# Slot pool for the normalised, routed rows and the pacing of each batch's deferred finishing steps in the attention phase

A Trainium2 kernel in Tile, reviewed for correctness before it was run.

## The reference

~~~python
import numpy as np
import jax
import jax.numpy as jnp
def _softmax(x, axis=-1):
    return jax.nn.softmax(x, axis=axis)
def _gelu(x):
    return jax.nn.gelu(x, approximate=True)
def _silu(x):
    return jax.nn.silu(x)
def _sigmoid(x):
    return jax.nn.sigmoid(x)
def _layernorm(x, axis=-1, eps=1e-05):
    m = jnp.mean(x, axis=axis, keepdims=True)
    v = jnp.var(x, axis=axis, keepdims=True)
    return (x - m) / jnp.sqrt(v + eps)
def _scatter_add(tgt, idx, src, axis=0):
    return tgt.at[idx].add(src)
def _segment_sum(src, seg, n):
    return jax.ops.segment_sum(src, seg, n)
kernel_name = 'mk_seq_preln_d1_jaxref_r8_dd3721'
def setup_inputs(seed: int=0):
    np.random.seed(seed)
    _w = jnp.asarray
    def _L0_attn_setup():
        import jax, jax.numpy as jnp
        import numpy as np
        B, L, D_IN, D_OUT, H, WIN = (1, 256, 128, 128, 16, 64)
        D_H = D_OUT // H
        key = jax.random.key(seed)
        ks = jax.random.split(key, 5)
        s = 0.02
        return {'x': jax.random.normal(ks[0], (B, L, D_IN), dtype=jnp.float32), 'Wq': jax.random.normal(ks[1], (D_IN, D_OUT), dtype=jnp.float32) * s, 'Wk': jax.random.normal(ks[2], (D_IN, D_OUT), dtype=jnp.float32) * s, 'Wv': jax.random.normal(ks[3], (D_IN, D_OUT), dtype=jnp.float32) * s, 'Wo': jax.random.normal(ks[4], (D_OUT, D_IN), dtype=jnp.float32) * s}
    _L0_attn_in = _L0_attn_setup()
    def _L0_ffn_setup():
        import jax, jax.numpy as jnp
        import numpy as np
        TOP_K = 2
        CAPACITY_FACTOR = 1.0
        key = jax.random.key(seed)
        ks = jax.random.split(key, 4)
        sl, bs, hs, ffn, E = (256, 8, 128, 512, 8)
        x = jax.random.normal(ks[0], (sl, bs, hs), dtype=jnp.float32)
        w_router = jax.random.normal(ks[1], (hs, E), dtype=jnp.float32) * 0.02
        w1 = jax.random.normal(ks[2], (E, hs, ffn), dtype=jnp.float32) * 0.02
        w2 = jax.random.normal(ks[3], (E, ffn, hs), dtype=jnp.float32) * 0.02
        bias = jnp.zeros((1, 1, hs), dtype=jnp.float32)
        return {'x': x, 'w_router': w_router, 'w1': w1, 'w2': w2, 'bias': bias}
    _L0_ffn_in = _L0_ffn_setup()
    _d = {'L0_attn_x': _L0_attn_in['x'], 'L0_attn_Wq': _L0_attn_in['Wq'], 'L0_attn_Wk': _L0_attn_in['Wk'], 'L0_attn_Wv': _L0_attn_in['Wv'], 'L0_attn_Wo': _L0_attn_in['Wo'], 'L0_ffn_w_router': _L0_ffn_in['w_router'], 'L0_ffn_w1': _L0_ffn_in['w1'], 'L0_ffn_w2': _L0_ffn_in['w2'], 'L0_ffn_bias': _L0_ffn_in['bias']}
    _x0 = _d['L0_attn_x']
    _d['L0_attn_x'] = jax.random.normal(jax.random.fold_in(jax.random.key(seed), 1), (8, 1024, 128), dtype=_x0.dtype)
    del _x0
    return _d
def reference(L0_attn_x, L0_attn_Wq, L0_attn_Wk, L0_attn_Wv, L0_attn_Wo, L0_ffn_w_router, L0_ffn_w1, L0_ffn_w2, L0_ffn_bias):
    def _L0_attn_ref(x, Wq, Wk, Wv, Wo):
        import jax, jax.numpy as jnp
        import numpy as np
        B, L, D_IN, D_OUT, H, WIN = (1, 256, 128, 128, 16, 64)
        D_H = D_OUT // H
        Bx, Lx, _ = x.shape
        W = min(WIN, Lx)
        scale = D_H ** (-0.5)
        def split_heads(t):
            return t.reshape(Bx, Lx, H, D_H).transpose(0, 2, 1, 3)
        q = split_heads(x @ Wq)
        k = split_heads(x @ Wk)
        v = split_heads(x @ Wv)
        offsets = jnp.arange(W) - (W - 1)
        idx = jnp.arange(Lx)[:, None] + offsets[None, :]
        invalid = idx < 0
        idx = jnp.clip(idx, 0, Lx - 1)
        k_win = jnp.take(k, idx, axis=2)
        v_win = jnp.take(v, idx, axis=2)
        scores = jnp.einsum('bhld,bhlwd->bhlw', q, k_win) * scale
        scores = jnp.where(invalid[None, None, :, :], -jnp.inf, scores)
        attn = jax.nn.softmax(scores, axis=-1)
        ctx = jnp.einsum('bhlw,bhlwd->bhld', attn, v_win)
        ctx = ctx.transpose(0, 2, 1, 3).reshape(Bx, Lx, D_OUT)
        return ctx @ Wo
    def _L0_ffn_ref(x, w_router, w1, w2, bias):
        import jax, jax.numpy as jnp
        import numpy as np
        TOP_K = 2
        CAPACITY_FACTOR = 1.0
        sl, bs, hs = x.shape
        E = w_router.shape[1]
        xf = x.reshape(-1, hs)
        T = xf.shape[0]
        capacity = int(CAPACITY_FACTOR * TOP_K * T / E)
        scores = jax.nn.softmax(xf @ w_router, axis=-1)
        expert_weights, top_experts = jax.lax.top_k(scores, TOP_K)
        flat_e = top_experts.reshape(-1)
        flat_w = expert_weights.reshape(-1)
        N = flat_e.shape[0]
        order = jnp.argsort(flat_e, stable=True)
        bin_ids = flat_e[order]
        tpe = jnp.zeros((E,), jnp.int32).at[flat_e].add(1)
        starts = jnp.cumsum(tpe) - tpe
        offsets = jnp.arange(N) - starts[bin_ids]
        valid = offsets < capacity
        slot = jnp.where(valid, bin_ids * capacity + offsets, E * capacity)
        src = order // TOP_K
        xb = jnp.zeros((E * capacity + 1, hs), x.dtype).at[slot].set(xf[src])
        xb = xb[:-1].reshape(E, capacity, hs)
        h = jax.nn.gelu(jnp.einsum('ech,ehf->ecf', xb, w1))
        y = jnp.einsum('ecf,efh->ech', h, w2).reshape(E * capacity, hs)
        yv = jnp.where(valid[:, None], y[jnp.minimum(slot, E * capacity - 1)], 0.0)
        out = jnp.zeros((T, hs), x.dtype).at[src].add(flat_w[order][:, None] * yv)
        return out.reshape(sl, bs, hs) + bias
    x = L0_attn_x
    x = x + _L0_attn_ref(_layernorm(x, axis=-1), L0_attn_Wq, L0_attn_Wk, L0_attn_Wv, L0_attn_Wo)
    x = x + _L0_ffn_ref(_layernorm(x, axis=-1), L0_ffn_w_router, L0_ffn_w1, L0_ffn_w2, L0_ffn_bias)
    return x
_drawn_inputs = setup_inputs
def setup_inputs(seed=0):
    import zlib
    import numpy as np
    out = dict(_drawn_inputs(seed))
    spreads = {'L0_ffn_bias': (0.0, 0.1)}
    factors = {'L0_attn_Wq': 8.0,
     'L0_attn_Wk': 8.0,
     'L0_attn_Wv': 8.0,
     'L0_attn_Wo': 7.971,
     'L0_ffn_w_router': 5.303,
     'L0_ffn_w1': 4.756,
     'L0_ffn_w2': 4.689}
    for name, (base, spread) in spreads.items():
        noise = np.random.default_rng([zlib.crc32(name.encode()), seed]).standard_normal(out[name].shape)
        drawn = base * np.exp(spread * noise) if base else spread * noise
        out[name] = jnp.asarray(drawn.astype(out[name].dtype))
    for name, factor in factors.items():
        out[name] = (out[name] * factor).astype(out[name].dtype)
    return out
~~~

## The kernel before

This version deadlocked:

~~~text
DeadlockException: Deadlock detected!
Tile w1_2_10645 (needed by I-10647, InstDMACopy from kernel.py::80) is waiting for a slot of tag 'w1' of pool 'wpool' (bufs=2); all of that tag's slots are held by w1_0_10386, w1_1_10427.
Tile w2_2_10646 (needed by I-10648, InstDMACopy from kernel.py::81) is waiting for a slot of tag 'w2' of pool 'wpool' (bufs=2); all of that tag's slots are held by w2_0_10387, w2_1_10428.
Tile xn2_5_0_6992 (needed by I-6996, InstTensorTensor from kernel.py::249) is waiting for a slot of tag 'xn2' of pool 'a2' (bufs=2); all of that tag's slots are held by xn2_3_0_5319, xn2_4_0_6538.
Tile s_6_0_1_7321 (needed by I-7324, InstMatmult from kernel.py::356) is waiting for a slot of tag 'u' of pool 'ps_u' (bufs=3); all of that tag's slots are held by s_6_0_0_7320, t_5_6_0_7240, t_5_6_1_7241.
If the tiles on a line above must be live at the same time, raise bufs= for their tag or give some of them another tag.
  line 786, in kernel: with _tile.TileContext(nc) as tc:
~~~

~~~python
from contextlib import ExitStack
import concourse.bass as bass
import concourse.tile as tile
from concourse import mybir
from concourse.masks import make_identity
from concourse._compat import with_exitstack
F32 = mybir.dt.float32
BF16 = mybir.dt.bfloat16
I32 = mybir.dt.int32
AF = mybir.ActivationFunctionType
ALU = mybir.AluOpType
AX = mybir.AxisListType
PSUM = bass.MemoryType.PSUM
DRAM = bass.MemoryType.DRAM
P = 128
D = 128
H = 16
DH = D // H
WIN = 64
E = 8
TOP_K = 2
FFN = 512
W = D + 4
EPS = 1e-5
NEG = -1.0e30
NQ = 4
PE_, DVE_, ACT_, POOL_ = (
    mybir.EngineType.PE, mybir.EngineType.DVE, mybir.EngineType.Activation,
    mybir.EngineType.Pool,
)
def bc(ap, n):
    return ap.unsqueeze(2).to_broadcast([ap.shape[0], ap.shape[1], n])
def bc_mid(ap, n):
    return ap.unsqueeze(1).to_broadcast([ap.shape[0], n, ap.shape[1]])
def run(steps, n=None):
    while n is None or n > 0:
        if next(steps, steps) is steps:
            break
        n = None if n is None else n - 1
@with_exitstack
def kernel_body(
    ctx: ExitStack,
    tc: tile.TileContext,
    x: bass.AP,
    wq: bass.AP,
    wk: bass.AP,
    wv: bass.AP,
    wo: bass.AP,
    w_router: bass.AP,
    w1: bass.AP,
    w2: bass.AP,
    bias: bass.AP,
    out: bass.AP,
):
    nc = tc.nc
    B, L, _ = x.shape
    NJ = L // P
    NT = B * NJ
    T = B * L
    CAP = TOP_K * T // E
    NSLOT = E * CAP
    NS = CAP // P
    NW = 2 * NJ
    LP = L + WIN
    HALF = L // 2
    KB = WIN + 32
    SCALE = DH ** -0.5
    const = ctx.enter_context(tc.tile_pool(name="const", bufs=1))
    big = ctx.enter_context(tc.tile_pool(name="big", bufs=1))
    wpool = ctx.enter_context(tc.tile_pool(name="wpool", bufs=2))
    dram = ctx.enter_context(tc.tile_pool(name="dram", bufs=1, space=DRAM))
    xb = dram.tile([NSLOT, W], F32, tag="xb", name="xb")
    acc = dram.tile([T + CAP, D], F32, tag="acc", name="acc")
    def apart(put, group):
        tc.declare_no_dep(put.ins, group=group, reason="no two of them write one row")
        tc.add_to_no_dep_group(group, put.ins)
    def load_w(e):
        w1_sb = wpool.tile([P, FFN], F32, tag="w1", name=f"w1_{e}")
        w2_sb = wpool.tile([P, FFN // P, D], F32, tag="w2", name=f"w2_{e}")
        nc.sync.dma_start(out=w1_sb, in_=w1[e])
        nc.sync.dma_start(out=w2_sb, in_=w2[e].rearrange("(c p) d -> p c d", p=P))
        return w1_sb, w2_sb
    ident = const.tile([P, P], F32, tag="ident", name="ident")
    with ExitStack() as ph:
        c1 = ph.enter_context(tc.tile_pool(name="c1", bufs=1))
        xr = ph.enter_context(tc.tile_pool(name="xr", bufs=5))
        a1 = ph.enter_context(tc.tile_pool(name="a1", bufs=1))
        a2 = ph.enter_context(tc.tile_pool(name="a2", bufs=2))
        a3 = ph.enter_context(tc.tile_pool(name="a3", bufs=3))
        ps_u = ph.enter_context(tc.tile_pool(name="ps_u", bufs=3, space=PSUM))
        ps_t = ph.enter_context(tc.tile_pool(name="ps_t", bufs=2, space=PSUM))
        ph.enter_context(tc.manual_schedule(engines={PE_, DVE_, ACT_, POOL_}))
        xrow = {}
        def load_x(b):
            if b < B:
                xrow[b] = xr.tile([P, NJ, D], F32, tag="x", name=f"x_{b}")
                x_b = x[b].rearrange("(j p) d -> p j d", p=P)
                for half in (slice(0, 4), slice(4, 8)) if b == 0 else (slice(0, 8),):
                    nc.sync.dma_start(out=xrow[b][:, half], in_=x_b[:, half])
        load_x(0)
        wq_in = c1.tile([P, D], F32, tag="wqi", name="wq_in")
        wk_in = c1.tile([P, D], F32, tag="wki", name="wk_in")
        wv_sb = c1.tile([P, D], F32, tag="wv", name="wv_sb")
        wo_sb = c1.tile([P, D], F32, tag="wo", name="wo_sb")
        wr_sb = c1.tile([P, E], F32, tag="wr", name="wr_sb")
        bias_sb = c1.tile([P, D], F32, tag="bias", name="bias_sb")
        for t_sb, t_in in (
            (wq_in, wq), (wk_in, wk), (wv_sb, wv), (wo_sb, wo), (wr_sb, w_router)
        ):
            nc.scalar.dma_start(out=t_sb, in_=t_in)
        nc.scalar.dma_start(
            out=bias_sb, in_=bias.rearrange("a b d -> (a b) d").to_broadcast([P, D])
        )
        make_identity(nc, ident)
        m32 = c1.tile([32, 4 * P + 2 * KB], F32, tag="m32", name="m32")
        ms_32 = m32[:, 0:KB]
        mt_32 = m32[:, KB : KB + 2 * P].rearrange("p (a k) -> p a k", a=2)
        mtf_32 = m32[:, KB + 2 * P : KB + 4 * P].rearrange("p (a k) -> p a k", a=2)
        pad_32 = m32[:, KB + 4 * P :]
        nc.gpsimd.memset(m32, 0.0)
        def select(t, cmp, base, pattern, mult):
            nc.gpsimd.affine_select(
                out=t, in_=t, compare_op=cmp, fill=NEG, base=base,
                pattern=pattern, channel_multiplier=mult,
            )
        select(ms_32, ALU.is_ge, -1, [[1, KB]], -1)
        select(ms_32, ALU.is_ge, WIN, [[-1, KB]], 1)
        for t in (mt_32, mtf_32):
            select(t, ALU.is_ge, -1, [[-32, 2], [1, P]], -1)
            select(t, ALU.is_ge, WIN, [[32, 2], [-1, P]], 1)
        select(mtf_32, ALU.is_ge, -WIN, [[0, 2], [1, P]], 0)
        select(pad_32, ALU.is_ge, -WIN, [[1, KB]], 32)
        i32s = c1.tile([P, 32], F32, tag="i32s", name="i32s")
        nc.vector.tensor_reduce(
            out=i32s, in_=ident.rearrange("p (g q) -> p q g", g=4), axis=AX.X, op=ALU.add
        )
        i32 = c1.tile([P, 8, 32], BF16, tag="i32", name="i32")
        nc.vector.tensor_copy(i32, bc_mid(i32s, 8))
        i32f = c1.tile([32, 4, 32], F32, tag="i32f", name="i32f")
        nc.vector.tensor_copy(i32f, bc_mid(i32s[0:32], 4))
        selr = c1.tile([P, 4], F32, tag="selr", name="selr")
        nc.vector.tensor_tensor(selr, i32s[:, 0:4], i32s[:, 4:8], ALU.add)
        nc.vector.tensor_tensor(selr, selr, i32s[:, 8:12], ALU.add)
        sel = c1.tile([P, 4, P], BF16, tag="sel", name="sel")
        nc.vector.tensor_scalar(sel, bc(selr, P), -1.0, None, ALU.mult)
        ident_b = c1.tile([P, P], BF16, tag="identb", name="ident_b")
        nc.vector.tensor_copy(ident_b, ident)
        padq = c1.tile([P, 4, 32], BF16, tag="padq", name="padq")
        nc.vector.tensor_copy(padq, bc(i32s[:, 0:4], 32))
        ms = c1.tile([P, 4, KB], BF16, tag="ms", name="ms")
        mt = c1.tile([P, 2, 2, P], BF16, tag="mt", name="mt")
        padk = c1.tile([P, 4, KB], BF16, tag="padk", name="padk")
        def masks():
            pmk = ps_u.tile([P, 2, 512], F32, tag="u", name="pmk")
            rep = i32f.rearrange("p n q -> p (n q)")
            nc.tensor.matmul(pmk[:, 0, :], lhsT=rep, rhs=m32[:, 0:512], start=True, stop=True)
            nc.tensor.matmul(
                pmk[:, 1, 0 : 2 * KB], lhsT=rep, rhs=m32[:, 512:], start=True, stop=True
            )
            mall = pmk.rearrange("p a k -> p (a k)")
            nc.vector.tensor_copy(ms, bc_mid(mall[:, 0:KB], 4))
            nc.vector.tensor_copy(
                mt.rearrange("p f a k -> p (f a k)"), mall[:, KB : KB + 4 * P]
            )
            nc.vector.tensor_copy(padk, bc_mid(mall[:, KB + 4 * P : 2 * KB + 4 * P], 4))
        wq_sb = c1.tile([P, D], F32, tag="wq", name="wq_sb")
        wk_sb = c1.tile([P, D], F32, tag="wk", name="wk_sb")
        for t_sb, t_in in ((wq_sb, wq_in), (wk_sb, wk_in)):
            nc.scalar.copy(
                t_sb.rearrange("p (g d r) -> p g d r", g=NQ, r=4),
                t_in.rearrange("p (g r d) -> p g d r", g=NQ, r=4),
            )
        lt = c1.tile([P, P], F32, tag="lt", name="lt")
        ones = c1.tile([P, P], F32, tag="ones", name="ones")
        rev = c1.tile([P, E], F32, tag="rev", name="rev")
        first_slot = c1.tile([P, E], F32, tag="fs", name="first_slot")
        tok = c1.tile([P, NT], F32, tag="tok", name="tok")
        zeros = c1.tile([P, NS, W], F32, tag="zeros", name="zeros")
        cnt = [
            c1.tile([P, NJ + 1, E], F32, tag=f"cnt{i}", name=f"cnt{i}") for i in range(2)
        ]
        last_cnt = None
        def late_constants():
            nc.gpsimd.memset(lt, 1.0)
            nc.gpsimd.affine_select(
                out=lt, in_=lt, compare_op=ALU.is_gt, fill=0.0, base=0,
                pattern=[[1, P]], channel_multiplier=-1,
            )
            nc.gpsimd.memset(ones, 1.0)
            for e in range(E):
                nc.gpsimd.memset(rev[:, e : e + 1], float(E - e))
                nc.gpsimd.memset(first_slot[:, e : e + 1], float(e * CAP))
            tok_i = c1.tile([P, NT], I32, tag="toki", name="tok_i")
            nc.gpsimd.iota(tok_i, pattern=[[P, NT]], base=0, channel_multiplier=1)
            nc.gpsimd.tensor_copy(tok, tok_i)
            nc.gpsimd.memset(zeros, 0.0)
            slot_i = c1.tile([P, NS], I32, tag="sloti", name="slot_i")
            nc.gpsimd.iota(slot_i, pattern=[[1, NS]], base=T, channel_multiplier=NS)
            nc.gpsimd.tensor_copy(zeros[:, :, W - 1], slot_i)
            nc.gpsimd.memset(cnt[1][:, NJ, :], 0.0)
        def clear_xb(e):
            nc.scalar.dma_start(
                out=xb[e * CAP : (e + 1) * CAP, :].rearrange("(p n) d -> p n d", p=P), in_=zeros
            )
        kt_b, kbd_b, qbd_b, xnt_b, mx_b = [], [], [], [], []
        for i in range(2):
            xnt_b.append(a1.tile([P, LP], F32, tag=f"xnt{i}", name=f"xnt{i}"))
            kt_b.append(a1.tile([P, LP], F32, tag=f"kt{i}", name=f"kt{i}"))
            kbd_b.append(a1.tile([P, 4, HALF + WIN], F32, tag=f"kbd{i}", name=f"kbd{i}"))
            qbd_b.append(a1.tile([P, 4, HALF], F32, tag=f"qbd{i}", name=f"qbd{i}"))
            mx_b.append(a1.tile([P, NQ, 32], F32, tag=f"mx{i}", name=f"mx{i}"))
            nc.gpsimd.memset(xnt_b[i][:, 0:WIN], 0.0)
            nc.gpsimd.memset(kt_b[i][:, 0:WIN], 0.0)
        vbd_b = [
            a1.tile([P, 4, NQ, 4, 32], F32, tag=f"vbd{k}", name=f"vbd{k}") for k in range(4)
        ]
        obd = a1.tile([P, 4, 32], F32, tag="obd", name="obd")
        nc.gpsimd.memset(obd, 0.0)
        for r in range(4):
            nc.gpsimd.memset(obd[:, r, DH * r : DH * (r + 1)], 1.0)
        def constant_parts(i):
            nc.gpsimd.memset(kbd_b[i], 0.0)
            nc.gpsimd.memset(qbd_b[i], 0.0)
            nc.gpsimd.memset(mx_b[i], 0.0)
            nc.gpsimd.memset(vbd_b[2 * i], 0.0)
            nc.gpsimd.memset(vbd_b[2 * i + 1], 0.0)
        def inv_sqrt(v, name, on):
            y = a2.tile(list(v.shape), F32, tag=f"ln_y{v.shape[1]}", name=f"y_{name}")
            t = a2.tile(list(v.shape), F32, tag=f"ln_t{v.shape[1]}", name=f"t_{name}")
            yi = y.bitcast(I32)
            nc.vector.tensor_scalar(yi, v.bitcast(I32), 1, None, ALU.logical_shift_right)
            nc.vector.tensor_scalar(yi, yi, -1, 0x5F3759DF, ALU.mult, ALU.add)
            on.tensor_scalar(v, v, -0.5, None, ALU.mult)
            for i in range(3):
                on.tensor_tensor(t, y, y, ALU.mult)
                on.tensor_tensor(t, t, v, ALU.mult)
                if on is nc.vector:
                    on.scalar_tensor_tensor(
                        v if i == 2 else y, t, 1.5, y, op0=ALU.add, op1=ALU.mult
                    )
                else:
                    on.tensor_scalar(t, t, 1.5, None, ALU.add)
                    on.tensor_tensor(v if i == 2 else y, t, y, ALU.mult)
        def center(src, dst, name, on):
            n = src.shape[1]
            s = a2.tile([P, n], F32, tag=f"ln_s{n}", name=f"s_{name}")
            nc.vector.tensor_reduce(out=s, in_=src, axis=AX.X, op=ALU.add)
            nc.vector.tensor_scalar(s, s, 1.0 / D, None, ALU.mult)
            on.tensor_tensor(dst, src, bc(s, D), ALU.subtract)
        def squares(rows, r, name):
            sq = a1.tile([P, D], F32, tag="ln_sq", name=f"sq_{name}")
            for j in range(rows.shape[1]):
                nc.scalar.activation(sq, rows[:, j], AF.Square, accum_out=r[:, j : j + 1])
        def scale(r, name, on, *parts):
            nc.vector.tensor_scalar(r, r, 1.0 / D, EPS, ALU.mult, ALU.add)
            inv_sqrt(r, name, on)
            for rows, cols in parts:
                on.tensor_tensor(rows, rows, bc(r[:, cols], D), ALU.mult)
        def layernorm(src, dst, name, on):
            n = src.shape[1]
            center(src, dst, name, on)
            yield
            r = a2.tile([P, n], F32, tag=f"ln_r{n}", name=f"r_{name}")
            squares(dst, r, name)
            yield
            scale(r, name, on, (dst, slice(0, n)))
        def transpose_tiles(src, dst, name, copy=nc.vector.tensor_copy):
            n = src.shape[1]
            pt = ps_t.tile([P, 4, P], F32, tag="pt", name=f"tp_{name}")
            for k in range(n):
                nc.tensor.transpose(pt[:, k, :], src[:, k, :], ident)
            copy(dst, pt[:, 0:n].rearrange("p k t -> p (k t)"))
        xns, qts, units, ctxs = {}, {}, {}, {}
        pairs = {}
        def normalise(b):
            xn = xns[b] = a2.tile([P, NJ, D], F32, tag="xn", name=f"xn_{b}")
            if b < 3:
                yield from layernorm(xrow[b], xn, f"a{b}", nc.gpsimd)
            else:
                center(xrow[b], xn, f"a{b}", nc.gpsimd)
                yield
                pairs[b - 3] = a2.tile([P, 2 * NJ], F32, tag="ln_rr", name=f"rr_{b}")
                squares(xn, pairs[b - 3][:, NJ:], f"a{b}")
            yield
        def normalise_half(b, i):
            if i == 0:
                xns[b] = a2.tile([P, NJ, D], F32, tag="xn", name=f"xn_{b}")
            half = slice(4 * i, 4 * i + 4)
            yield from layernorm(xrow[b][:, half], xns[b][:, half], f"a{b}_{i}", nc.vector)
            yield
        def turn(b, i):
            transpose_tiles(
                xns[b][:, 4 * i : 4 * i + 4],
                xnt_b[b % 2][:, WIN + i * HALF : WIN + (i + 1) * HALF], f"x{b}_{i}",
                nc.scalar.copy if b else nc.vector.tensor_copy,
            )
        def queries_keys(b, i):
            if i == 0:
                qts[b] = a2.tile([P, L], F32, tag="qt", name=f"qt_{b}")
            xnt, qt, kt = xnt_b[b % 2], qts[b], kt_b[b % 2]
            cols = slice(i * HALF, (i + 1) * HALF)
            pcols = slice(WIN + i * HALF, WIN + (i + 1) * HALF)
            pq = ps_t.tile([P, 512], F32, tag="pt", name=f"pq_{b}_{i}")
            nc.tensor.matmul(pq, lhsT=wq_sb, rhs=xnt[:, pcols], start=True, stop=True)
            nc.scalar.mul(qt[:, cols], pq, SCALE)
            pk = ps_t.tile([P, 512], F32, tag="pt", name=f"pk_{b}_{i}")
            nc.tensor.matmul(pk, lhsT=wk_sb, rhs=xnt[:, pcols], start=True, stop=True)
            nc.vector.tensor_copy(kt[:, pcols], pk)
        def diagonal(vbd):
            return bass.AP(
                tensor=vbd.tensor, offset=vbd.offset,
                ap=[list(vbd.ap[0]), list(vbd.ap[1]), [32 + DH, 4], [1, DH]],
            )
        def values(b, i):
            xnt = xnt_b[b % 2]
            pv = ps_t.tile([P, 4, D], F32, tag="pt", name=f"pv_{b}_{i}")
            for k in range(4):
                w0 = (4 * i + k) * 64
                nc.tensor.matmul(
                    pv[:, k, :], lhsT=xnt[:, w0 : w0 + P], rhs=wv_sb, start=True, stop=True
                )
            vbd = vbd_b[i].rearrange("p k g r c -> p (k g) (r c)")
            nc.scalar.copy(
                diagonal(vbd), pv.rearrange("p k (g r d) -> p (k g) r d", g=NQ, r=4)
            )
        def steps_of(*calls):
            for call, *args in calls:
                call(*args)
                yield
        def prepare(b):
            return steps_of(
                (turn, b, 0), (turn, b, 1), (queries_keys, b, 0), (queries_keys, b, 1),
                *((values, b, i) for i in range(4)),
            )
        def spread(b, i):
            qt, kt, qbd, kbd = qts[b], kt_b[b % 2], qbd_b[i], kbd_b[i]
            for r in range(4):
                nc.sync.dma_start(
                    out=qbd[r::4, r, :], in_=qt[r::4, i * HALF : (i + 1) * HALF]
                )
                nc.sync.dma_start(
                    out=kbd[r::4, r, :], in_=kt[r::4, i * HALF : (i + 1) * HALF + WIN]
                )
        def quad(g):
            return slice(32 * g, 32 * (g + 1))
        def upper(mx):
            return mx.rearrange("p g c -> p (g c)").bitcast(BF16)[:, 1::2]
        def scores(b, j):
            c0 = (j % 4) * P
            qt, kbd, mx = qts[b], kbd_b[j // 4], mx_b[j % 2]
            for u in range(2):
                units[u] = ps_u.tile([P, 2, 512], F32, tag="u", name=f"s_{b}_{j}_{u}")
            def place(g, qs):
                return units[g // 2][qs, g % 2, 0 : 4 * KB].rearrange("p (r k) -> p r k", r=4)
            for g in range(NQ):
                nc.tensor.matmul(
                    place(g, slice(0, P)),
                    lhsT=i32[quad(g), 0:4, :].rearrange("p n q -> p (n q)"), rhs=ms[quad(g)],
                    start=True, stop=False, skip_group_check=True, tile_position=(32 * g, 0),
                )
            if j == 0:
                for g in range(NQ):
                    nc.tensor.matmul(
                        place(g, slice(0, P)),
                        lhsT=padq[quad(g)].rearrange("p n q -> p (n q)"), rhs=padk[quad(g)],
                        start=False, stop=False, skip_group_check=True,
                        tile_position=(32 * g, 0),
                    )
            for blk in range(4):
                for g in range(NQ):
                    q0 = j * P + 32 * blk
                    nc.tensor.matmul(
                        place(g, slice(32 * blk, 32 * (blk + 1))),
                        lhsT=qt[quad(g), q0 : q0 + 32],
                        rhs=kbd[quad(g), :, c0 + 32 * blk : c0 + 32 * blk + KB],
                        start=False, stop=True, skip_group_check=True,
                        tile_position=(32 * g, 32 * blk),
                    )
            for u in range(2):
                nc.vector.tensor_reduce(
                    out=mx[:, 2 * u : 2 * u + 2, 0:4],
                    in_=units[u][:, :, 0 : 4 * KB].rearrange("p g (r k) -> p g r k", r=4),
                    axis=AX.X, op=ALU.max,
                )
            top = upper(mx).rearrange("p (g c) -> p g c", g=NQ)
            for k in range(2):
                part = slice(4 * k, 4 * k + 4)
                nc.vector.tensor_tensor(
                    mx[:, :, 4 * k + 4 : 4 * k + 8], mx[:, :, part], top[:, :, part], ALU.subtract
                )
        def turn_max(b, j):
            pm = ps_t.tile([P, P], BF16, tag="pt", name=f"pm_{b}_{j}")
            nc.tensor.transpose(pm, upper(mx_b[j % 2]), ident_b)
            mxt = a2.tile([P, 2, 64], BF16, tag="mxt", name=f"mxt_{b}_{j}")
            nc.scalar.copy(mxt.rearrange("p w q -> p (w q)"), pm)
            return mxt
        def probs(b, j, mxt):
            kt, qbd = kt_b[b % 2], qbd_b[j // 4]
            pr = a2.tile([P, NQ, 2, 4, 64], F32, tag="pr", name=f"pr_{b}_{j}")
            for u in range(2):
                units[u] = ps_u.tile([P, 2, 2, 4, 64], F32, tag="u", name=f"t_{b}_{j}_{u}")
            for hq in range(2):
                for g in range(NQ):
                    to = units[g // 2][:, g % 2, :, :, 32 * hq : 32 * (hq + 1)]
                    if j:
                        nc.tensor.matmul(
                            to, lhsT=mt[quad(g), 0, hq, :],
                            rhs=i32[quad(g)].rearrange("p (w r) q -> p w r q", w=2),
                            start=hq == 0, stop=False, skip_group_check=True,
                            tile_position=(32 * g, 0),
                        )
                        continue
                    for w in range(2):
                        nc.tensor.matmul(
                            to[:, w], lhsT=mt[quad(g), 1 - w, hq, :], rhs=i32[quad(g), 0:4],
                            start=hq == 0 and w == 0, stop=False, skip_group_check=True,
                            tile_position=(32 * g, 0),
                        )
            for w in range(2):
                q0 = j * P + 64 * w
                c0 = q0 % HALF
                for g in range(NQ):
                    nc.tensor.matmul(
                        units[g // 2][:, g % 2, w], lhsT=kt[quad(g), q0 : q0 + P],
                        rhs=qbd[quad(g), :, c0 : c0 + 64],
                        start=False, stop=False, skip_group_check=True,
                        tile_position=(32 * g, 0),
                    )
            for r in range(4):
                for g in range(NQ):
                    nc.tensor.matmul(
                        units[g // 2][:, g % 2, :, r, :], lhsT=sel[quad(g), r, :],
                        rhs=mxt[quad(g)], start=False, stop=True, skip_group_check=True,
                        tile_position=(32 * g, 0),
                    )
            for u in range(2):
                nc.scalar.activation(pr[:, 2 * u : 2 * u + 2], units[u], AF.Exp)
            return pr
        def attend(b, j, pr, ctT):
            vbd = vbd_b[j // 2]
            av = ps_t.tile([P, 2, P], F32, tag="pt", name=f"av_{b}_{j}")
            for w in range(2):
                for r in range(4):
                    for g in range(NQ):
                        nc.tensor.matmul(
                            av[quad(g), 0, 64 * w : 64 * (w + 1)],
                            lhsT=vbd[:, 2 * (j % 2) + w, g, r, :], rhs=pr[:, g, w, r, :],
                            start=r == 0, stop=r == 3,
                            skip_group_check=True, tile_position=(0, 32 * g),
                        )
            for r in range(4):
                for g in range(NQ):
                    nc.tensor.matmul(
                        av[quad(g), 1, :], lhsT=obd[:, r, :], rhs=pr[:, g, :, r, :],
                        start=r == 0, stop=r == 3,
                        skip_group_check=True, tile_position=(0, 32 * g),
                    )
            rd = a3.tile([P, P], F32, tag="rd", name=f"rd_{b}_{j}")
            nc.vector.reciprocal(rd, av[:, 1])
            nc.vector.tensor_tensor(ctT[:, j * P : (j + 1) * P], av[:, 0], rd, ALU.mult)
        pieces, whole = [0], {}
        def finish(b, j0, j1, last=False):
            nonlocal last_cnt
            n, name = j1 - j0, f"{b}_{j0}"
            fours = [(i, min(4, n - i)) for i in range(0, n, 4)]
            ctT, rows = ctxs[b][:, j0 * P : j1 * P], xrow[b][:, j0:j1]
            tiles = slice(b * NJ + j0, b * NJ + j1)
            def small(tag, *shape, dtype=F32):
                if last:
                    return a1.tile(
                        [P, n, *shape], dtype, tag=f"{tag}_{j0}", name=f"{tag}_{name}"
                    )
                if (tag, b) not in whole:
                    whole[tag, b] = a2.tile(
                        [P, NJ, *shape], dtype, tag=tag, name=f"{tag}_{name}"
                    )
                return whole[tag, b][:, j0:j1]
            on = nc.vector if last else nc.gpsimd
            for i, m in fours:
                po = ps_t.tile([P, 4, D], F32, tag="pt", name=f"po_{name}_{i}")
                for k in range(m):
                    nc.tensor.matmul(
                        po[:, k, :], lhsT=ctT[:, (i + k) * P : (i + k + 1) * P],
                        rhs=wo_sb, start=True, stop=True,
                    )
                nc.vector.tensor_tensor(rows[:, i : i + m], po[:, 0:m], rows[:, i : i + m], ALU.add)
                yield
            xe2 = small("xn2", W)
            xn2 = xe2[:, :, 0:D]
            if n == NJ:
                center(rows, xn2, f"f{name}", on)
                yield
                r = pairs.pop(b)
                squares(xn2, r[:, 0:NJ], f"f{name}")
                yield
                scale(r, f"f{name}", on, (xn2, slice(0, NJ)), (xns[b + 3], slice(NJ, 2 * NJ)))
            else:
                yield from layernorm(rows, xn2, f"f{name}", on)
            nc.gpsimd.tensor_copy(xe2[:, :, D + 3], tok[:, tiles])
            yield
            xT2 = a1.tile(
                [P, n * P], F32, tag=f"xT2_{j0}" if last else f"xT2_{n}", name=f"xT2_{name}"
            )
            for i, m in fours:
                transpose_tiles(xn2[:, i : i + m], xT2[:, i * P : (i + m) * P], f"r{name}_{i}")
                yield
            def keep():
                t0 = b * L + j0 * P
                nc.sync.dma_start(
                    out=acc[t0 : t0 + n * P, :].rearrange("(j p) d -> p j d", p=P), in_=rows
                )
            plg = ps_t.tile([P, NJ, E], F32, tag="pt", name=f"plg_{name}")[:, 0:n]
            for j in range(n):
                nc.tensor.matmul(
                    plg[:, j, :], lhsT=xT2[:, j * P : (j + 1) * P], rhs=wr_sb,
                    start=True, stop=True,
                )
            lmx = small("lmx")
            nc.vector.tensor_reduce(out=lmx, in_=plg, axis=AX.X, op=ALU.max)
            pe = small("pe", E)
            nc.vector.tensor_tensor(pe, plg, bc(lmx, E), ALU.subtract)
            nc.scalar.activation(pe, pe, AF.Exp)
            yield
            if not last:
                nc.gpsimd.tensor_tensor(rows, rows, bc_mid(bias_sb, n), ALU.add)
                keep()
            lsum = small("lsum")
            nc.vector.tensor_reduce(out=lsum, in_=pe, axis=AX.X, op=ALU.add)
            nc.vector.reciprocal(lsum, lsum)
            nc.vector.tensor_tensor(pe, pe, bc(lsum, E), ALU.mult)
            hot = []
            for k in range(TOP_K):
                top = xe2[:, :, D + k]
                nc.vector.tensor_reduce(out=top, in_=pe, axis=AX.X, op=ALU.max)
                rk = small(f"rk{k}", E)
                nc.vector.tensor_tensor(rk, pe, bc(top, E), ALU.is_equal)
                nc.vector.tensor_tensor(rk, rk, bc_mid(rev, n), ALU.mult)
                r1 = xe2[:, :, D + 2] if k == 0 else small("r1")
                nc.vector.tensor_reduce(out=r1, in_=rk, axis=AX.X, op=ALU.max)
                oh = small(f"oh{k}", E)
                nc.vector.tensor_tensor(oh, rk, bc(r1, E), ALU.is_equal)
                hot.append(oh)
                if k == 0:
                    nc.vector.scalar_tensor_tensor(
                        pe, oh, -2.0, pe, op0=ALU.mult, op1=ALU.add
                    )
                    if not last:
                        yield
            both = small("both", E)
            nc.vector.tensor_tensor(both, hot[0], hot[1], ALU.add)
            if not last:
                yield
            both_f = both.rearrange("p j e -> p (j e)")
            pc = ps_t.tile([P, 2, NJ * E], F32, tag="pt", name=f"pc_{name}")
            for i, by in enumerate((lt, ones)):
                nc.tensor.matmul(pc[:, i, 0 : n * E], lhsT=by, rhs=both_f, start=True, stop=True)
            yield
            earlier, total = (
                pc[:, i, 0 : n * E].rearrange("p (j e) -> p j e", e=E) for i in range(2)
            )
            cn, before = cnt[pieces[0] % 2], last_cnt
            pieces[0] += 1
            if before is None:
                before = cnt[1][:, NJ, :]
            nc.vector.tensor_copy(cn[:, 0, :], before)
            for j in range(n):
                nc.vector.tensor_tensor(cn[:, j + 1, :], total[:, j, :], cn[:, j, :], ALU.add)
            last_cnt = cn[:, n, :]
            if not last:
                yield
            pos = small("pos", E)
            nc.vector.tensor_tensor(pos, earlier, cn[:, 0:n, :], ALU.add)
            over = small("over", E)
            nc.vector.tensor_scalar(over, pos, float(CAP), float(4 * NSLOT), ALU.is_ge, ALU.mult)
            nc.vector.tensor_tensor(pos, pos, over, ALU.add)
            nc.vector.tensor_tensor(pos, pos, bc_mid(first_slot, n), ALU.add)
            slots = []
            if not last:
                yield
            for k in range(TOP_K):
                nc.vector.tensor_tensor(hot[k], hot[k], pos, ALU.mult)
                sl = small(f"sl{k}")
                nc.vector.tensor_reduce(out=sl, in_=hot[k], axis=AX.X, op=ALU.add)
                si = small(f"si{k}", dtype=I32)
                nc.vector.tensor_copy(si, sl)
                slots.append(si)
            for j in range(n):
                for k in range(TOP_K):
                    put = nc.gpsimd.indirect_dma_start(
                        out=xb[:, :],
                        out_offset=bass.IndirectOffsetOnAxis(ap=slots[k][:, j : j + 1], axis=0),
                        in_=xe2[:, j, :],
                        in_offset=None,
                        bounds_check=NSLOT - 1,
                        oob_is_err=False,
                    )
                    apart(put, "xb")
                yield
            if last:
                nc.gpsimd.tensor_tensor(rows, rows, bc_mid(bias_sb, n), ALU.add)
                keep()
        load_x(1)
        constant_parts(0)
        run(normalise_half(0, 0))
        masks()
        turn(0, 0)
        queries_keys(0, 0)
        spread(0, 0)
        constant_parts(1)
        late_constants()
        load_x(2)
        tiles = [(b, j) for b in range(B) for j in range(NJ)]
        scores(0, 0)
        values(0, 0)
        mxt = turn_max(0, 0)
        rest = normalise_half(0, 1)
        run(rest, 1)
        behind = [
            (rest, iter((2,))),
            (
                steps_of(
                    (turn, 0, 1), (queries_keys, 0, 1), (spread, 0, 1),
                    *((values, 0, i) for i in (1, 2, 3)),
                ),
                iter((0, 3, 1, 1, 1)),
            ),
            (normalise(1), iter((0, 1, 1, 1))),
            (normalise(2), iter((0, 0, 0, 0, 1, 1, 1))),
        ]
        todo = None
        for i, (b, j) in enumerate(tiles):
            end = b == B - 1
            if j == 0:
                ctxs[b] = a2.tile([P, L], F32, tag="ctx", name=f"ctx_{b}")
                load_x(b + 3)
                spread(b, 1) if b else None
                if not end:
                    pace = (0, 1, 1, 1, 2, 1, 0, 1, 0, 1) if b else (0, 0, 0, 0, 2, 2, 1, 1, 1, 1)
                    behind.append((prepare(b + 1), iter(pace)))
            if j == 6 and b + 3 < B:
                behind.append((normalise(b + 3), iter((1, 1))))
            if j == (5 if b else 6) and not end:
                spread(b + 1, 0)
            if b == 0 and j:
                clear_xb(j - 1)
            if b == 0 and j == NJ - 1:
                clear_xb(j)
                nc.scalar.dma_start(
                    out=acc[T:, :].rearrange("(p n) d -> p n d", p=P), in_=zeros[:, :, 0:D]
                )
            if i + 1 < len(tiles):
                scores(*tiles[i + 1])
            if todo is not None:
                attend(*todo)
            if j == 0 and 1 <= b <= 5:
                pace = (1, 2, 1, 1, 0, 2, 1, 1)
                pace += (2, 2, 3, 3, 2) if b == 5 else (1, 1, 1, 1, 1, 2, 1, 1, 2, 1)
                behind.append((finish(b - 1, 0, NJ), iter(pace)))
            if j == 4 and b in (5, 6):
                behind.append((finish(b, 0, 4), iter((2, 1, 1, 0, 1, 1, 2, 1, 2, 1, 1, 2))))
            if j == 0 and b in (6, 7):
                pace = (2, 1, 1, 0, 1, 1, 2, 1, 2, 2, 2) if b == 6 else (2, 1, 1, 1, 1, 2, 1, 4)
                behind.append((finish(b - 1, 4, NJ), iter(pace)))
            if end and j == 4:
                behind.append((finish(b, 0, 4, True), iter((2, 2, 1, 1))))
            if end and j == 6:
                behind.append((finish(b, 4, 6, True), iter((2, 1))))
            todo = (b, j, probs(b, j, mxt), ctxs[b])
            if i + 1 < len(tiles):
                mxt = turn_max(*tiles[i + 1])
            for steps, pace in behind:
                run(steps, next(pace, 0))
        attend(*todo)
        behind = [steps for steps, pace in behind] + [finish(B - 1, 6, NJ, True)]
        while behind:
            behind = [steps for steps in behind if next(steps, steps) is not steps]
    NG = CAP // 512
    NC = FFN // P
    with ExitStack() as ph:
        f2 = ph.enter_context(tc.tile_pool(name="f2", bufs=2))
        f3 = ph.enter_context(tc.tile_pool(name="f3", bufs=3))
        f4 = ph.enter_context(tc.tile_pool(name="f4", bufs=8))
        ps_tr = ph.enter_context(tc.tile_pool(name="ps_tr", bufs=2, space=PSUM))
        ps_h = ph.enter_context(tc.tile_pool(name="ps_h", bufs=4, space=PSUM))
        ps_y = ph.enter_context(tc.tile_pool(name="ps_y", bufs=2, space=PSUM))
        ws, xes, gates, dests = {}, {}, {}, {}
        def load_e(e):
            ws[e] = load_w(e)
            xe = f2.tile([P, NS, W], F32, tag="xe", name=f"xe_{e}")
            nc.sync.dma_start(
                out=xe, in_=xb[e * CAP : (e + 1) * CAP, :].rearrange("(p n) d -> p n d", p=P)
            )
            xes[e] = xe
        def route_e(e):
            g0, g1, r0, tk = (xes[e][:, :, D + i] for i in range(4))
            gt = f4.tile([P, NS], F32, tag="gt", name=f"gt_{e}")
            first = f2.tile([P, NS], F32, tag="first", name=f"first_{e}")
            dest = f4.tile([P, NS], I32, tag="dest", name=f"dest_{e}")
            nc.vector.tensor_scalar(first, r0, float(E - e), None, ALU.is_equal)
            nc.vector.tensor_tensor(gt, g0, g1, ALU.subtract)
            nc.vector.tensor_tensor(gt, gt, first, ALU.mult)
            nc.vector.tensor_tensor(gt, gt, g1, ALU.add)
            nc.vector.tensor_copy(dest, tk)
            gates[e], dests[e] = gt, dest
        def stage_t(e, g):
            pt = ps_tr.tile([P, 4, P], F32, tag="tr", name=f"xt_{e}_{g}")
            for k in range(4):
                nc.tensor.transpose(pt[:, k, :], xes[e][:, 4 * g + k, 0:D], ident)
            xt = f3.tile([P, 512], F32, tag="xt", name=f"xts_{e}_{g}")
            nc.vector.tensor_copy(xt, pt.rearrange("p k t -> p (k t)"))
            return xt
        def stage_h(e, g, xt):
            hT = f3.tile([P, NC, 512], F32, tag="hT", name=f"hT_{e}_{g}")
            for c in range(NC):
                hp = ps_h.tile([P, 512], F32, tag="h", name=f"hp_{e}_{g}_{c}")
                nc.tensor.matmul(
                    hp, lhsT=ws[e][0][:, c * P : (c + 1) * P], rhs=xt, start=True, stop=True
                )
                nc.scalar.activation(hT[:, c, :], hp, AF.Gelu_apprx_tanh)
            return hT
        def stage_y(e, g, hT):
            yp = ps_y.tile([P, 4, D], F32, tag="y", name=f"yp_{e}_{g}")
            for k in range(4):
                for c in range(NC):
                    nc.tensor.matmul(
                        yp[:, k, :], lhsT=hT[:, c, k * P : (k + 1) * P], rhs=ws[e][1][:, c, :],
                        start=c == 0, stop=c == NC - 1,
                    )
            ye = f4.tile([P, 4, D], F32, tag="ye", name=f"ye_{e}_{g}")
            nc.vector.tensor_tensor(ye, yp, bc(gates[e][:, 4 * g : 4 * g + 4], D), ALU.mult)
            for k in range(4):
                n = 4 * g + k
                put = nc.gpsimd.indirect_dma_start(
                    out=acc[:, :],
                    out_offset=bass.IndirectOffsetOnAxis(ap=dests[e][:, n : n + 1], axis=0),
                    in_=ye[:, k, :],
                    in_offset=None,
                    bounds_check=T + CAP - 1,
                    oob_is_err=True,
                    compute_op=ALU.add,
                )
                apart(put, f"acc{e}")
        items = [(e, g) for e in range(E) for g in range(NG)]
        load_e(0)
        route_e(0)
        xts, hts = {0: stage_t(*items[0])}, {}
        for n in range(len(items) + 1):
            if n < len(items) and items[n][1] == 1 and items[n][0] + 1 < E:
                load_e(items[n][0] + 1)
                route_e(items[n][0] + 1)
            if n + 1 < len(items):
                xts[n + 1] = stage_t(*items[n + 1])
            if n < len(items):
                hts[n] = stage_h(*items[n], xts.pop(n))
            if 0 <= n - 1 < len(items):
                stage_y(*items[n - 1], hts.pop(n - 1))
        out_f = out.rearrange("b l d -> (b l) d")
        step = T // 8
        for i in range(8):
            rows = slice(i * step, (i + 1) * step)
            queue = nc.sync if i % 2 else nc.scalar
            queue.dma_start(
                out=out_f[rows, :].rearrange("(p n) d -> p (n d)", p=P),
                in_=acc[rows, :].rearrange("(p n) d -> p (n d)", p=P),
            )
_INS = [
    "L0_attn_x", "L0_attn_Wq", "L0_attn_Wk", "L0_attn_Wv", "L0_attn_Wo",
    "L0_ffn_w_router", "L0_ffn_w1", "L0_ffn_w2", "L0_ffn_bias",
]
_OUTS = [((8, 1024, 128), "float32")]
def kernel(**inputs):
    import numpy as _np
    import concourse.bacc as _bacc
    import concourse.tile as _tile
    from concourse import mybir as _mybir
    from concourse.bass_utils import run_bass_kernel_spmd as _run
    nc = _bacc.Bacc("TRN2", target_bir_lowering=False, num_devices=1)
    arrays, args = {}, []
    for name in _INS:
        a = _np.ascontiguousarray(inputs[name])
        arrays[f"in_{name}_dram"] = a
        args.append(nc.dram_tensor(f"in_{name}_dram", a.shape, _mybir.dt.from_np(a.dtype), kind="ExternalInput").ap())
    for i, (shape, dtype) in enumerate(_OUTS):
        dt = _mybir.dt.from_np(_np.dtype(dtype))
        args.append(nc.dram_tensor(f"out_{i}_dram", shape, dt, kind="ExternalOutput").ap())
    with _tile.TileContext(nc) as tc:
        kernel_body(tc, *args)
    r = _run(nc, [arrays], core_ids=[0])
    got = tuple(r.results[0][f"out_{i}_dram"] for i in range(len(_OUTS)))
    return got[0]
~~~

## The change

The change removes a slot deadlock on tag `xn2`, the 132-column rows that each batch normalises, routes and scatters into `xb`. The shared `xn2` tiles move from the two-buffer pool `a2` to the three-buffer pool `a3`, so three batches may hold their rows at once. For batches 0 to 3 the tail of `finish` now runs one step per trip. The 21 steps take 20 trips and the scatters on the Pool queue are spread evenly.

~~~diff
--- before.py
+++ after.py
@@ -470,9 +470,9 @@
                     return a1.tile(
                         [P, n, *shape], dtype, tag=f"{tag}_{j0}", name=f"{tag}_{name}"
                     )
                 if (tag, b) not in whole:
-                    whole[tag, b] = a2.tile(
+                    whole[tag, b] = (a3 if tag == "xn2" else a2).tile(
                         [P, NJ, *shape], dtype, tag=tag, name=f"{tag}_{name}"
                     )
                 return whole[tag, b][:, j0:j1]
             on = nc.vector if last else nc.gpsimd
@@ -653,9 +653,9 @@
             if todo is not None:
                 attend(*todo)
             if j == 0 and 1 <= b <= 5:
                 pace = (1, 2, 1, 1, 0, 2, 1, 1)
-                pace += (2, 2, 3, 3, 2) if b == 5 else (1, 1, 1, 1, 1, 2, 1, 1, 2, 1)
+                pace += (2, 2, 3, 3, 2) if b == 5 else (1,) * 12
                 behind.append((finish(b - 1, 0, NJ), iter(pace)))
             if j == 4 and b in (5, 6):
                 behind.append((finish(b, 0, 4), iter((2, 1, 1, 0, 1, 1, 2, 1, 2, 1, 1, 2))))
             if j == 0 and b in (6, 7):
~~~

## The check

The check is the build for the chip, then a run in the instruction-level simulator with its race detector on. The run must end, and the outputs must be finite and agree with the reference within bounds. The ways it can end:

A. it passes
B. a data race: two accesses to the same memory (SBUF, PSUM or DRAM) that nothing orders, a PSUM bank conflict among them
C. a semaphore race: a wait that different increments can meet, or an increment or clear that is not ordered with a wait and can change what the wait sees
D. deadlock or hang: instructions wait on each other for ever, whether the build finds the cycle, the simulator stops, or the run times out
E. NaN or inf turns up in an output or on the way
F. wrong values: finite, but they differ from the reference by more than the check allows
G. a read of memory that was never written or still holds another tile's data, or an access out of bounds
H. the build refuses the kernel: no space, an operand or instruction that the hardware rules do not allow, or a check of the builder such as low-precision accumulation
I. the chip stops the program with an error

## The review, before the run

**Slots of `xn2`, in program order.** PE, DVE, ACT and Pool run in traced order under `manual_schedule`, and Pool both first writes a shared `xn2` tile and issues its last put, so each allocation of `xn2` must find a slot already released by earlier code.
- A full `finish` has 21 steps. `xn2` is first written in step 3, and the last put is step 21.
- The new pace sums to 9 + 12 = 21 over 20 trips. `xn2_{b-1}` therefore lives from trip (b,1) to (b+2,3).
- `xn2_3` at (4,1) takes the slot that `xn2_0` left at (3,3). `xn2_4` at (5,1) follows `xn2_1`, which ends at (4,3).
- `xn2_5` at (5,4) follows `xn2_2`, which ends at (5,3). `xn2_6` at (6,4) follows `xn2_3`, which ends at (6,3).
- Three slots are enough, with no trip to spare. The reported cycle is gone, and the `w1`, `w2` and `s_6_0_1` lines of the old message were its consequences.

**Other tags touched by the pace.**
- `si0`/`si1` live from step 14 to step 21. `si_3` spans (5,4) to (6,3), `si_4` (6,2) to (6,4), and `si_5` starts at (6,5). Two slots hold.
- `oh_3` ends at (5,4), and `oh_4` ends at (6,2) as `oh_5` starts. Two slots hold.
- `pc` holds one of the two `ps_t` slots over steps 11 to 13. Those spans never overlap: (5,1)–(5,3), (6,0)–(6,1), (6,3)–(6,4), (6,7)–(7,0).
- `xT2_8` and `xT2_4` have one slot each and disjoint spans.

**Counting order.** `last_cnt` must advance in token order. The count steps fall at (5,2) for batch 3, (6,1) for batch 4, (6,4) and (7,0) for batch 5, (7,4) and (7,7) for batch 6. This is safe.

**Races and DRAM.** Puts into `xb` go to distinct slots, and overflow indices fall past `bounds_check`. `clear_xb` is outside the no-dependency group. The `acc` adds share a group only within one expert. None of this changed.

**PSUM.** `ps_u` takes 3×2 banks and `ps_t` takes 2, which makes 8. The second phase uses 2+4+2. Safe.

**SBUF space, bytes per partition during the attention phase.** This deserves the least trust, because the change adds a whole slot.
- `const` is 512. `wpool` is 2×(2048+2048) = 8192 and stays open across both phases.
- `c1` is about 22400. The largest parts are `zeros` 16·132·4 = 8448 and `m32` 2816, and the rest is small constants.
- `xr` is 5×4096 = 20480.
- `a1` is about 103200:
  - `vbd` 32768, `kbd` 18432, `qbd` 16384
  - `xnt` and `kt` 17408 together
  - `xT2_*` 9216
  - per-piece tiles of the last batch 6944
  - `mx`, `obd` and `ln_sq` 2048
- `a2` without `xn2` is 2×23584 = 47168: `pr` 8192, `xn`, `qt` and `ctx` 4096 each, `mxt` 256, router tiles 2272, layer-norm scratch 576.
- `a3` has `rd` at 3×512 = 1536.

One `xn2` tile is 8·132·4 = 4224. With two of them the old total is 211936. With three the new total is 216160.

The Trainium skill's "SBUF — State Buffer" page gives 224 KiB per partition less 16 KiB of DMA-descriptor scratch, which is 212992. The old layout fits with 1056 to spare, and the new one is 3168 over. All these pools are open together, so nothing can share the space. Tiles of 32 partitions still cost their full width on every partition. Rounding of small tiles cannot recover 3 KiB.

The remaining doubt is the exact limit that the builder enforces. If it allowed about 212 KiB, the schedule above looks sound.

**Numerics.** Unchanged: three Newton steps, masks added and the row maximum subtracted by matmuls.

Chances: A 0.20, B 0.01, C 0.01, D 0.05, E 0.01, F 0.02, G 0.01, H 0.68, I 0.01.

Forecast: H

## The result

The version was refused by the build.

~~~text
ValueError: Not enough space for pool "a3" with 13.875 kb per partition, max_allocated=0 in MemoryType.SB. There was 10.625 kb per partition left
  Pool allocated at kernel.py:89
  line 787, in kernel: kernel_body(tc, *args)
~~~

## The repair

A later version passed the same check. Against the failing version:

~~~diff
--- before.py
+++ after.py
@@ -81,6 +81,7 @@
         nc.sync.dma_start(out=w2_sb, in_=w2[e].rearrange("(c p) d -> p c d", p=P))
         return w1_sb, w2_sb
     ident = const.tile([P, P], F32, tag="ident", name="ident")
+    spare = const.tile([P, NS], F32, tag="spare", name="spare")
     with ExitStack() as ph:
         c1 = ph.enter_context(tc.tile_pool(name="c1", bufs=1))
         xr = ph.enter_context(tc.tile_pool(name="xr", bufs=5))
@@ -175,7 +176,7 @@
         rev = c1.tile([P, E], F32, tag="rev", name="rev")
         first_slot = c1.tile([P, E], F32, tag="fs", name="first_slot")
         tok = c1.tile([P, NT], F32, tag="tok", name="tok")
-        zeros = c1.tile([P, NS, W], F32, tag="zeros", name="zeros")
+        zeros = c1.tile([P, W], F32, tag="zeros", name="zeros")
         cnt = [
             c1.tile([P, NJ + 1, E], F32, tag=f"cnt{i}", name=f"cnt{i}") for i in range(2)
         ]
@@ -196,11 +197,13 @@
             nc.gpsimd.memset(zeros, 0.0)
             slot_i = c1.tile([P, NS], I32, tag="sloti", name="slot_i")
             nc.gpsimd.iota(slot_i, pattern=[[1, NS]], base=T, channel_multiplier=NS)
-            nc.gpsimd.tensor_copy(zeros[:, :, W - 1], slot_i)
+            nc.gpsimd.tensor_copy(spare, slot_i)
+            nc.gpsimd.memset(zeros[:, W - 1 :], float(4 * T))
             nc.gpsimd.memset(cnt[1][:, NJ, :], 0.0)
         def clear_xb(e):
             nc.scalar.dma_start(
-                out=xb[e * CAP : (e + 1) * CAP, :].rearrange("(p n) d -> p n d", p=P), in_=zeros
+                out=xb[e * CAP : (e + 1) * CAP, :].rearrange("(p n) d -> p n d", p=P),
+                in_=bc_mid(zeros, NS),
             )
         kt_b, kbd_b, qbd_b, xnt_b, mx_b = [], [], [], [], []
         for i in range(2):
@@ -646,7 +649,8 @@
             if b == 0 and j == NJ - 1:
                 clear_xb(j)
                 nc.scalar.dma_start(
-                    out=acc[T:, :].rearrange("(p n) d -> p n d", p=P), in_=zeros[:, :, 0:D]
+                    out=acc[T:, :].rearrange("(p n) d -> p n d", p=P),
+                    in_=bc_mid(zeros[:, 0:D], NS),
                 )
             if i + 1 < len(tiles):
                 scores(*tiles[i + 1])
@@ -700,7 +704,7 @@
             nc.vector.tensor_tensor(gt, g0, g1, ALU.subtract)
             nc.vector.tensor_tensor(gt, gt, first, ALU.mult)
             nc.vector.tensor_tensor(gt, gt, g1, ALU.add)
-            nc.vector.tensor_copy(dest, tk)
+            nc.vector.tensor_tensor(dest, tk, spare, ALU.min)
             gates[e], dests[e] = gt, dest
         def stage_t(e, g):
             pt = ps_tr.tile([P, 4, P], F32, tag="tr", name=f"xt_{e}_{g}")
~~~

## Which parts matter

Each of these was run through the same check:

- only the part of the repair at lines 178 to 178 (from `zeros = c1.tile([P, NS, W], F32, tag="zeros", name="zeros")`) of the failing version: was refused by the build ("IndexError: too many indices for AP: access pattern is 2-dimensional, but 3 were indexed /   line 787, in kernel: kernel_body(tc, *args) /   line 610, in kernel_body: late_constants()")
- only the part of the repair at lines 203 to 203 (from `out=xb[e * CAP : (e + 1) * CAP, :].rearrange("(p n) d -> p n d", p=P),`) of the failing version: was refused by the build ("ValueError: Cannot broadcast to fewer dimensions /   line 788, in kernel: kernel_body(tc, *args) /   line 646, in kernel_body: clear_xb(j - 1)")
- only the part of the repair at lines 649 to 649 (from `out=acc[T:, :].rearrange("(p n) d -> p n d", p=P), in_=zeros[:, :, 0:D`) of the failing version: was refused by the build ("IndexError: slice (Some(0), Some(128), None) for dimension 1 is out of range [0, 16] for [128, 16, 132] /   line 788, in kernel: kernel_body(tc, *args) /   line 650, in kernel_body: in_=bc_mid(zeros[:, 0:D], NS),")
- the repair without its part at lines 178 to 178 (from `zeros = c1.tile([P, NS, W], F32, tag="zeros", name="zeros")`) of the failing version: was refused by the build ("IndexError: slice (Some(131), None, None) for dimension 1 is out of range [0, 16] for [128, 16, 132] /   line 791, in kernel: kernel_body(tc, *args) /   line 613, in kernel_body: late_constants()")
- the repair without its part at lines 199 to 199 (from `nc.gpsimd.tensor_copy(zeros[:, :, W - 1], slot_i)`) of the failing version: was refused by the build ("IndexError: too many indices for AP: access pattern is 2-dimensional, but 3 were indexed /   line 790, in kernel: kernel_body(tc, *args) /   line 612, in kernel_body: late_constants()")
- the repair without its part at lines 203 to 203 (from `out=xb[e * CAP : (e + 1) * CAP, :].rearrange("(p n) d -> p n d", p=P),`) of the failing version: was refused by the build ("AssertionError: in_.size() = 16896, out.size() = 270336 in_.shape = (128, 132), out.shape = (128, 16, 132) /   line 790, in kernel: kernel_body(tc, *args) /   line 647, in kernel_body: clear_xb(j - 1)")

## Why

The fault is one line of the change: `whole[tag, b] = (a3 if tag == "xn2" else a2).tile(`. It moves `xn2` from a pool with `bufs=2` to one with `bufs=3`, in a layout that had no room for a third tile of that size.

One `xn2` tile is `[P, NJ, W]` in fp32, which is 8·132·4 = 4224 bytes per partition. Pool `a3` previously held only `rd`, 3·512 = 1536 bytes. After the change it needs 1536 + 3·4224 = 14208 bytes, exactly the "13.875 kb" of the message.

The pools `const`, `big`, `wpool`, `c1`, `xr`, `a1` and `a2` are open together with `a3` and opened before it. They leave "10.625 kb", which is 10880 bytes. The shortfall is 3.25 kb, or 3328 bytes.

Read backwards, the same figures explain the version before. Its `a2` held two more `xn2` tiles (8448 bytes) and its `a3` took 1536, so about 896 bytes were left. It could be laid out and got as far as the deadlock, but 896 bytes cannot hold another 4224. The pacing line `(1,) * 12` allocates nothing and has no part in the refusal.

The repair keeps the third slot and the pace, and finds the bytes elsewhere. `zeros = c1.tile([P, W], F32, tag="zeros", name="zeros")` replaces 16·132·4 = 8448 bytes with 528. `spare` adds 16·4 = 64 to `const`. The net saving of 7840 bytes, with 528 rounded up to 544 in whole 32-byte units, covers the 3328 that were missing.

The other lines make the smaller tile usable:
- `clear_xb` and the clearing of `acc[T:, :]` now read one row repeated through `bc_mid(..., NS)`.
- The last column used to hold a different overflow row, T + 16p + n, for each empty slot. A shared row cannot hold that, so it holds `float(4 * T)` = 32768.
- `nc.vector.tensor_tensor(dest, tk, spare, ALU.min)` restores the old destinations. Real tokens are below T = 8192 and pass unchanged, while empty slots take the value in `spare`.
- `spare` lives in `const` because the second phase reads it after `c1` has closed.

The part runs agree that these lines hang together by shape. Line 178 alone fails at the old three-index write in `late_constants()`, and the broadcast lines 203 or 649 alone fail on the old three-dimensional tile. The repair without line 178 fails on `zeros[:, W - 1 :]`. Without line 199 or line 203 it fails on the mismatch with the smaller tile. None of these runs reached a space error, so it is the arithmetic that picks out line 178 as the line that frees the space.

The repair is a cure. The bytes are really gone, and the version with the third slot and the new pace passed the whole check, so the earlier deadlock is gone too. Whether the third slot without the new pace, or the new pace without the third slot, would have ended that deadlock was not run. Nor was the repair run without its `ALU.min` line or without `spare`.

## On a chip

The build stops before anything reaches a chip, so no run shows harm there. The limit is real all the same: the Trainium skill's "SBUF — State Buffer" page gives 224 KiB per partition with about 208 KiB usable after the DMA-descriptor scratch. A layout about 3 KiB over that would have to come out of the reserve for descriptors, which this kernel's `nc.gpsimd.indirect_dma_start` calls rely on; what that would do was not shown.

## The review in hindsight

The review was right, and its per-partition sum decided it. It counted one `xn2` tile as 4224 bytes, added every pool open in the attention phase, and found the layout 3168 bytes over 212992. The tool's figures give 3328. The message does not say what makes up the 160 bytes between the two; the sum already counts small tiles in whole 32-byte units.

Checking that the old layout fitted, with about 1 KiB to spare, was the useful cross-check. The version before had been laid out and had deadlocked later, so a sum that put it over the limit would have been wrong. The tool's figures put its real margin near 896 bytes.

The sum also listed `zeros` as the largest tile of `c1` at 8448 bytes, which is the tile that the repair shrank.

The slot trace, which found three slots enough, is consistent with the repair passing with the same slots and pace. The statement that the `w1`, `w2` and `s_6_0_1` lines of the old message were consequences of the `xn2` wait was not tested separately.

## What to carry to other kernels

When a slot deadlock is answered with another buffer, multiply the tile's bytes per partition by the new count and add every pool open at the same time before trusting the schedule. On trn2 the sum must stay under about 208 KiB per partition, and a version that already built shows only that the old total fitted, not that there is room left. If there is none, look for a large constant tile that repeats one row: here a broadcast read of a single row freed more than the new slot cost, once the column that differed between rows had been supplied another way.
